# A change to a kernel

A Trainium2 kernel in raw Bass. Each change is traced through the code before it is run; then its result is given, and at the end why.

## The inputs

From the reference program:

~~~python
kernel_name = 'mk_pixart_seq_d4_seqx_r8_919e9a'
~~~

The reference program's inputs, by name, type and shape:

~~~text
x: float32 [8, 256, 128]
cond_1024: float32 [8, 128]
ctx_768: float32 [8, 1601, 96]
L0_xcond_ln1_w: float32 [128]
L0_xcond_ln1_b: float32 [128]
L0_xcond_g1_w: float32 [128, 128]
L0_xcond_g1_b: float32 [128]
L0_xcond_b1_w: float32 [128, 128]
L0_xcond_b1_b: float32 [128]
L0_xcond_ln2_w: float32 [128]
L0_xcond_ln2_b: float32 [128]
L0_xcond_g2_w: float32 [128, 128]
L0_xcond_g2_b: float32 [128]
L0_xcond_b2_w: float32 [128, 128]
L0_xcond_b2_b: float32 [128]
L0_xcond_sa_wq: float32 [128, 1024]
L0_xcond_sa_wkv: float32 [128, 2048]
L0_xcond_sa_wo: float32 [1024, 128]
L0_xcond_sa_bo: float32 [128]
L0_xcond_ca_lnc_w: float32 [96]
L0_xcond_ca_lnc_b: float32 [96]
L0_xcond_ca_wq: float32 [128, 1024]
L0_xcond_ca_wkv: float32 [96, 2048]
L0_xcond_ca_wo: float32 [1024, 128]
L0_xcond_ca_bo: float32 [128]
L0_xcond_ff_w1: float32 [128, 512]
L0_xcond_ff_b1: float32 [512]
L0_xcond_ff_w2: float32 [512, 128]
L0_xcond_ff_b2: float32 [128]
L1_xcond_W_ada: float32 [128, 768]
L1_xcond_b_ada: float32 [768]
L1_xcond_W_qkv: float32 [128, 384]
L1_xcond_b_qkv: float32 [384]
L1_xcond_W_proj: float32 [128, 128]
L1_xcond_b_proj: float32 [128]
L1_xcond_W_ctx: float32 [96, 128]
L1_xcond_b_ctx: float32 [128]
L1_xcond_W_q: float32 [128, 128]
L1_xcond_W_k: float32 [128, 128]
L1_xcond_W_v: float32 [128, 128]
L1_xcond_W_out: float32 [128, 128]
L1_xcond_b_out: float32 [128]
L1_xcond_W_fc1: float32 [128, 512]
L1_xcond_b_fc1: float32 [512]
L1_xcond_W_fc2: float32 [512, 128]
L1_xcond_b_fc2: float32 [128]
L2_xcond_n1_w: float32 [128, 256]
L2_xcond_n1_b: float32 [256]
L2_xcond_n2_w: float32 [128, 256]
L2_xcond_n2_b: float32 [256]
L2_xcond_n3_w: float32 [128, 256]
L2_xcond_n3_b: float32 [256]
L2_xcond_q1: float32 [128, 1024]
L2_xcond_k1: float32 [128, 1024]
L2_xcond_v1: float32 [128, 1024]
L2_xcond_o1_w: float32 [1024, 128]
L2_xcond_o1_b: float32 [128]
L2_xcond_q2: float32 [128, 1024]
L2_xcond_k2: float32 [96, 1024]
L2_xcond_v2: float32 [96, 1024]
L2_xcond_o2_w: float32 [1024, 128]
L2_xcond_o2_b: float32 [128]
L2_xcond_ff_w1: float32 [128, 1024]
L2_xcond_ff_b1: float32 [1024]
L2_xcond_ff_w2: float32 [512, 128]
L2_xcond_ff_b2: float32 [128]
L3_xcond_adaln_w: float32 [1152, 128]
L3_xcond_adaln_b: float32 [1152]
L3_xcond_qn_w: float32 [8]
L3_xcond_qn_b: float32 [8]
L3_xcond_kn_w: float32 [8]
L3_xcond_kn_b: float32 [8]
L3_xcond_ca_in_w: float32 [384, 128]
L3_xcond_ca_in_b: float32 [384]
L3_xcond_ca_out_w: float32 [128, 128]
L3_xcond_ca_out_b: float32 [128]
L3_xcond_cond_w: float32 [128, 96]
L3_xcond_cond_b: float32 [128]
L3_xcond_w1: float32 [512, 128]
L3_xcond_w3: float32 [512, 128]
L3_xcond_w2: float32 [128, 512]
~~~

## The kernel

This version passes the check below. Parts that the changes do not touch are left out, as marked.

~~~python
from contextlib import ExitStack
import concourse.bass as bass
from concourse import mybir
F32 = mybir.dt.float32
BF16 = mybir.dt.bfloat16
F16 = mybir.dt.float16
ALU = mybir.AluOpType
ACT = mybir.ActivationFunctionType
AX = mybir.AxisListType
P = 128
B, N, D = 8, 256, 128
M, DC = 1601, 96
H = 16
QT = N // P
CT = -(-M // P)
LAST = M - (CT - 1) * P
MP = CT * P
FF = 4
BANK = 512
RING, SCORES, PROBS = 3, 3, 4
EPS0, EPS1 = 1e-5, 1e-6
class Attention:
    def __init__(self, sub, wide, cross, rope=False, src=None, vbias=False):
        self.sub, self.wide, self.cross, self.rope = sub, wide, cross, rope
        self.src, self.vbias = src, vbias
        self.heads = 2 if wide else 4
        self.units = 2 * (H // self.heads)
        self.keys = M if cross else N
        self.kt = -(-self.keys // P)
# ... lines 30 to 35 left out
        self.ahead = not (cross and wide)
# ... lines 37 to 47 left out
        else:
            maxima = [("max", (h, None), 0) for h in range(self.heads)]
        if self.fold:
            maxima.append(("shift", 0, 0))
        jobs += maxima + vals if self.ahead else vals + maxima
        self.jobs = jobs
        kinds = [kind for kind, _, _ in jobs]
        self.last_max = len(kinds) - 1 - kinds[::-1].index("max")
        self.first_max = kinds.index("max")
        self.last_val = len(kinds) - 1 - kinds[::-1].index("val") if wide else None
        self.shift_job = kinds.index("shift") if self.fold else None
        pairs = [(h, h + 1) for h in range(0, self.heads, 2)]
        self.chunks = [[(h, t) for h in pair] for t in range(self.kt) for pair in pairs]
        self.per_tile = len(pairs)
        self.weigh = [[(h, c, m) for c in range(t * self.per_tile, (t + 1) * self.per_tile)
                       for m, (h, _) in enumerate(self.chunks[c])] for t in range(self.kt)]
        self.head = made = min(SCORES, len(self.chunks))
        self.steps = []
        for t in range(self.kt):
            self.steps.append(("values", t))
            upto = min((t + 1) * self.per_tile + SCORES, len(self.chunks))
            self.steps += [("scores", c) for c in range(made, upto)]
            made = max(made, upto)
    def last_like(self, c, slots):
        return len(self.chunks) - 1 - (len(self.chunks) - 1 - c) % slots
    def tiles_of(self, c):
        return c // self.per_tile + 1
    def cost(self, kind, i, k):
        if kind == "val":
            return 300
        if self.fold and kind == "op":
            return BANK // 2
        if kind == "max":
            return self.kc[k][1] if self.cross else BANK
        if kind == "shift":
            return 300
        w = (2 * N if self.wide else N) if i == 0 else self.kc[i - 1][1]
        if self.rope:
            return 4 * w if k else w
        return 2 * w
    def last_unit(self, u):
        n = self.units - 2 + u
        return n // 4, n % 4
    def rows(self, t):
        return min(P, self.keys - t * P)
    def sum_steps(self, c):
        return max(c, 1)
    def slot_uses(self, r):
        return len(self.jobs[r::RING])
WIDE = {0: Attention(0, True, False, rope=True), 1: Attention(1, True, True, rope=True),
        6: Attention(6, True, False), 7: Attention(7, True, True)}
NARROW = {3: Attention(3, False, False, vbias=True), 4: Attention(4, False, True, src=0),
          9: Attention(9, False, False), 10: Attention(10, False, True, src=1, vbias=True)}
ATT = {**WIDE, **NARROW}
FFN = {2: 0, 5: 1, 8: 2, 11: 3}
END = 12
NARROW_AT = {s: i for i, s in enumerate(NARROW)}
ATTS = [ATT[s] for s in sorted(ATT)]
def prelude(s):
# ... lines 107 to 113 left out
        hidden = 2 if FFN[s - 1] < 2 else 4
        out += [("ln", s - 1, 0)] + [("ff", s - 1, j) for j in range(hidden)] + [("ffout", s - 1, 0)]
    if s != END:
        out.append(("ln", s, 0))
    if s in NARROW and not NARROW[s].cross:
        out += [("val", s, j) for j in range(len(NARROW[s].vjobs))]
    if s == 9:
        out += [("hn", s, 0), ("hn", s, 1)]
    return out
LATENCY = {"ctx": 700, "gate": 700, "src": 500, "val": 900, "ln": 5000, "ff": 1200, "ffout": 1500, "hn": 4000}
def spread_over(t, costs):
    steps = len(t.steps)
    n = max(1, steps - (3 if not t.ahead else 1))
    total, at, due = sum(c for c, _ in costs), 0, []
    for c, wait in costs:
        due.append(at + wait)
        at += c
    cuts = [sum(d < total * i / n for d in due) for i in range(1, n)]
    return cuts + [len(costs)] * (steps - n + 1)
SQ, SK, SV, SQS, SKS, SO = 0, 256, 384, 512, 768, 896
STAGE = SO + P
NQ, NK, NO, NV = 0, 4 * P, 8 * P, 12 * P
NCOLS = 12 * P + 4 * 32
N_MOD = 27
C_MODB = 0
C_LNW = C_MODB + N_MOD
C_LNB = C_LNW + 12
C_CLNW = C_LNB + 12
C_CLNB = C_CLNW + 1
C_SRCB = C_CLNB + 1
C_FFB = C_SRCB + 2
C_QB = C_FFB + 4 * 8
C_KB = C_QB + 16
C_NEGK = C_KB + 16
C_NEGQ = C_NEGK + 1
C_HEAD = C_NEGQ + 1
C_COND = C_HEAD + 4
C_END = C_COND + B
R_OUT = 0
R_VB = 12
R_END = 16
R_PARTS = (0, 32, 64)
R_COLS = -(-R_END // 3) * P
K_ID, K_SEL, K_PART = 0, P, 2 * P
K_END = 3 * P
SHIFT = 64.0
# ... lines 160 to 162 left out
    def __init__(self, sem, of, credit=0):
        self.sem, self.credit = sem, credit
# ... lines 165 to 176 left out
    def pre(self, b, s, u, c):
        return b * self.total + (self.base["pre", s, u] + c + self.credit)
    def at(self, b, t, g, c=0):
        i, v = g
        ph = ("att", t.sub)
        inc = self.inc[ph]
        fixed = self.base[ph] + v * inc + c + self.credit
        if not isinstance(i, int):
            return b * self.total + i * (4 * inc) + (fixed + self.gap[ph])
        return b * self.total + (fixed + 4 * i * inc + (self.gap[ph] if (i, v) != (0, 0) else 0))
def build(nc, a):
    with ExitStack() as ctx:
        def sb(name, shape, dt=F32):
            return ctx.enter_context(nc.sbuf_tensor(name, shape, dt))
        def psum(name, shape):
            return ctx.enter_context(nc.psum_tensor(name, shape, F32))
        def sem(name):
            return ctx.enter_context(nc.semaphore(name))
# ... lines 195 to 250 left out
        o_raw = sb("o_raw", [P, N])
        o_inv = sb("o_inv", [P, N])
        attn = sb("attn", [P, 2, N])
# ... lines 254 to 264 left out
        o_acc = psum("o_acc", [P, BANK])
# ... lines 266 to 268 left out
        N_MOD_FIRST = 2 * CT
# ... lines 270 to 272 left out
        mod_scale = ff_g_flat[:, 0:12 * B].rearrange("p (m b) -> p m b", b=B)
        def units(per):
            def of(p):
                return per(ATT[p[1]]) if p[0] == "att" else 0
            return of
        def steps(kind, n=1, step=None):
            def of(p):
                if p[0] == "att":
                    return 0
                return n * sum(k == kind and step in (None, j) for k, _, j in prelude(p[1]))
            return of
        def ring_jobs(r):
            def of(p):
                if p[0] == "att":
                    return ATT[p[1]].slot_uses(r)
                return len(prelude(p[1])[r::RING])
            return of
        def pass_end(n):
            return lambda p: n if p == ("pre", END, 1) else 0
        def count(name, of, credit=0):
            return Count(sem(name), of, credit)
        job_full = count("job_full", lambda p: sum(ring_jobs(r)(p) for r in range(RING)))
        slot_free = [count(f"slot_free{r}", ring_jobs(r), 1) for r in range(RING)]
        op_ready = count("op_ready", units(lambda t: t.ops), 1)
        rope_sum = count("rope_sum", units(lambda t: t.ops if t.rope else 0), 1)
        rope_high = count("rope_high", units(lambda t: t.ops if t.rope else 0))
        q_split = count("q_split", units(lambda t: 0 if t.wide else 1))
        values_set = count("values_set", units(lambda t: 0 if t.wide else 1))
        max_ready = count("max_ready", units(lambda t: 1))
        shift_ready = count("shift_ready", units(lambda t: 0 if t.fold else 1))
        scores_full = count("scores_full", units(lambda t: len(t.chunks)))
        exp_done = count("exp_done", units(lambda t: len(t.chunks)), 1)
        av_done = count("av_done", units(lambda t: t.kt), 1)
        o_copied = count("o_copied", units(lambda t: 0 if t.wide else 1))
        sums_spread = count("sums_spread", units(lambda t: 0 if t.wide else 1))
        inv_ready = count("inv_ready", units(lambda t: 1))
        attn_ready = count("attn_ready", units(lambda t: 1), 1)
        weight_step = count("weight_step", units(lambda t: t.sum_steps(t.kt - 1) if t.wide else 0), 1)
        wide_sums = count("wide_sums", units(lambda t: 1 if t.wide else 0), 1)
        wide_projected = count("wide_projected", units(lambda t: 1 if t.wide else 0), 3)
        stage_used = count("stage_used", units(lambda t: 1 if t.wide else 0), 3)
        narrow_projected = count("narrow_projected", units(lambda t: 0 if t.wide else 1))
        stage_in = [count(f"stage_in{w}", units(lambda t: 4 if t.wide else 0)) for w in range(2)]
        wo_in = [count(f"wo_in{w}", units(lambda t: 4 if t.wide else 0)) for w in range(2)]
        x_in_done = count("x_in_done", pass_end(32))
        ctx_in_done = count("ctx_in_done", pass_end(64))
# ... lines 319 to 343 left out
        N_CONST = 10
        block = ctx.enter_context(nc.Block())
        def unit(t, n):
            return (n // 4, n % 4) if 0 <= n < t.units else None
        def is_first(g):
            return isinstance(g[0], int) and tuple(g) == (0, 0)
        def pre_items(s, u):
            return [("pre", s, u, m) for m in range(len(prelude(s)))]
        def job_items(t, g, kinds=("op", "val", "max", "shift")):
            return [("job", t, g, j) for j, (kind, _, _) in enumerate(t.jobs) if kind in kinds]
        def plan(t, g, n1, n2, nxt):
            steps = len(t.steps)
            if n1 is None or is_first(g):
                if n1 is None:
                    items = pre_items(nxt.sub if nxt else END, 0) + (job_items(nxt, (0, 0)) if nxt else [])
                else:
                    items = pre_items(t.sub, 1) + job_items(t, n1)
                    if t.ahead:
                        items += job_items(t, n2, ("op",))
                cuts = [0] * (steps - 1) + [len(items)]
            else:
                items = job_items(t, n1)
                if t.ahead:
                    items = job_items(t, n1, ("max", "shift", "val") if t.cross else ("val",))
                if t.ahead and n2 is not None:
                    items += job_items(t, n2, ("op",))
                cuts = [-(-len(items) * (n + 2) // (steps + 1)) for n in range(steps)]
            before = 0
            if t.cross:
                cuts = spread_over(t, [item_cost(one) for one in items])
                before = RING if items and items[0][0] == "job" else 0
                cuts = [max(before, c) for c in cuts]
            cuts = [0, before] + cuts
            return [items[a0:a1] for a0, a1 in zip(cuts, cuts[1:])]
        def item_cost(one):
            if one[0] == "pre":
                kind = prelude(one[1])[one[3]][0]
                return LATENCY[kind], LATENCY[kind] if kind in ("ln", "hn", "ffout") else 0
            t, j = one[1], one[3]
            cost = t.cost(*t.jobs[j])
            return cost, cost if t.jobs[j][0] == "shift" else 0
        def prepared(t, g, n1, nxt):
            if n1 is not None:
                return t, n1
            return (nxt, (0, 0)) if nxt else None
        def uses(eng, t, prev, nxt, one):
            def peeled(n):
                one(t, [unit(t, n + k) for k in range(-1, 3)], (prev, nxt))
# ... lines 392 to 398 left out
                def at(v):
                    return (i, v) if v < 4 else (i + 1, v - 4)
                for v in range(2, 6):
                    one(t, [at(v + k) for k in range(-1, 3)], (prev, nxt))
            for n in range(t.units - 2, t.units):
                peeled(n)
        def whole_pass(eng, item, start, one, end=lambda t: None):
            for it in pre_items(0, 0) + job_items(ATTS[0], (0, 0)):
                item(it)
            start(ATTS[0], (0, 0))
            for n, t in enumerate(ATTS):
                uses(eng, t, ATTS[n - 1] if n else None, ATTS[n + 1] if n + 1 < len(ATTS) else None, one)
            end(ATTS[-1])
            for it in pre_items(END, 1):
                item(it)
        def maxima_ahead(t, n2):
            return job_items(t, n2, ("max",)) if not t.cross and n2 is not None else []
        def keys_from(t, u):
            if not t.cross:
                return (n_t if t.sub == 9 else h_t)[:, u, :]
            if t.src is not None or t.sub == 1:
                return src_t[:, u, :]
            return ctx_t[:, u, :]
        def bias_row(r):
            p0, c0 = R_PARTS[r % 3], r // 3 * P
            return ones[p0:p0 + 1, :], rows[p0:p0 + 1, c0:c0 + P]
        def norms_before(s, m):
            return sum(kind == "ln" for kind, _, _ in prelude(s)[:m])
        def attention_before(s):
            return ATTS[-1] if s == END else ATTS[[t.sub for t in ATTS].index(s) - 1]
        def projected(t):
            return wide_projected if t.wide else narrow_projected
        @block.sync
        def _(sp):
            for dst, name in ((cols[:, :], "cols"), (rows[:, :], "rows"), (squares[:, :], "squares"),
                              (rope_cos[:, :], "rope_cos"), (rope_sin[:, :], "rope_sin"),
                              (narrow_w[:, :, :].rearrange("p a c -> p (a c)"), "narrow_w"),
                              (src_w[:, :, :].rearrange("p a c -> p (a c)"), "src_w"),
                              (ff1_w[:, :], "ff1_w")):
                sp.dma_start(dst, a[name]).then_inc(const_in, 16)
            mods = a["mod_w"].rearrange("p (m c) -> p m c", c=P)
            sp.dma_start(mod_w, mods[:, 0:N_MOD_FIRST, :]).then_inc(const_in, 16)
            sp.dma_start(mod_w_rest[:, 0:N_MOD - N_MOD_FIRST, :], mods[:, N_MOD_FIRST:, :]).then_inc(const_in, 16)
            sp.dma_start(ff2_w[:, :, :, :].rearrange("p l f d -> p (l f d)"), a["ff2_w"]).then_inc(const_in, 16)
            tokens = a["x"].rearrange("(b u) (t p) d -> b u p t d", u=2, p=P)
            context = a["ctx"].rearrange("(b u) m d -> b u m d", u=2)
            result = a["out"].rearrange("(b u) (t p) d -> b u p t d", u=2, p=P)
            def load(b):
                full = (CT - 1) * P
                for u in range(2):
                    sp.dma_start(x_in[:, u, :, :], tokens[b, u, :, :, :]).then_inc(x_in_done.sem, 16)
                for u in range(2):
                    sp.dma_start(ctx_in[:, u, 0:CT - 1, :], context[b, u, 0:full, :].rearrange("(t p) d -> p t d", p=P))\
                        .then_inc(ctx_in_done.sem, 16)
                    sp.dma_start(ctx_in[0:LAST, u, CT - 1, :], context[b, u, full:M, :]).then_inc(ctx_in_done.sem, 16)
            def weights(b, t):
                w = SO if t.rope else SQS
                blob = a[f"wide{t.sub}"]
                def one(i, slot):
                    sp.wait_ge(stage_used.sem, stage_used.at(b, t, (i, 2 * slot), -2))
                    sp.sem_inc(waited_sp, 1)
                    sp.dma_start(stage[:, slot, 0:w], blob[i * 2 + slot, :, 0:w]).then_inc(stage_in[slot].sem, 16)
                    sp.wait_ge(wide_projected.sem, wide_projected.at(b, t, (i, 2 * slot), -2))
                    sp.sem_inc(waited_sp, 1)
                    sp.dma_start(wo_stage[:, slot, :], blob[i * 2 + slot, :, w:w + P]).then_inc(wo_in[slot].sem, 16)
                one(0, 0)
                one(0, 1)
                with sp.Fori(1, t.units // 4) as i:
                    one(i, 0)
                    one(i, 1)
            def one_pass(b, more):
                for s in WIDE:
                    weights(b, WIDE[s])
                if more:
                    sp.wait_ge(job_full.sem, job_full.pre(b, 1, 1, 8))
                    sp.sem_inc(waited_sp, 1)
                    load(b + 1)
                for u in range(2):
                    sp.wait_ge(x_out_ready.sem, x_out_ready.pre(b, END, u, 1))
                    sp.sem_inc(waited_sp, 1)
                    sp.dma_start(result[b, u, :, :, :], x_out[:, u, :, :]).then_inc(x_out_sent.sem, 16)
                sp.wait_ge(x_out_sent.sem, x_out_sent.pre(b, END, 1, 16))
                sp.sem_inc(x_out_free.sem, 2)
            sp.sem_inc(x_out_free.sem, 2)
            load(0)
            with sp.Fori(0, B // 2 - 1) as b:
                one_pass(b, True)
            one_pass(B // 2 - 1, False)
        @block.gpsimd
        def _(pool):
# ... lines 489 to 498 left out
            def program(b):
                def item(one):
                    if one[0] != "pre":
                        return
                    _, sp, u, m = one
                    kind, s, j = prelude(sp)[m]
                    if kind == "ctx" and j == 0:
                        pool.wait_ge(ctx_mv_ready.sem, ctx_mv_ready.pre(b, sp, u, 1))
                        pool.tensor_tensor(ctx_var[:, :], ctx_mv[:, :, 1], eps0[:, 0:CT], ALU.add)\
                            .then_inc(ctx_var_ready.sem, 1)
                        pool.wait_ge(ctx_var_ready.sem, ctx_var_ready.pre(b, sp, u, 1))
                        pool.tensor_tensor(ctx_rstd[:, :], ctx_var[:, :], minus_half[:, 0:CT], ALU.pow)\
                            .then_inc(ctx_rstd_ready.sem, 1)
                    elif kind == "ln":
                        n = norms_before(sp, m) + 1
                        eps = eps0 if s // 3 in (0, 2) else eps1
                        pool.wait_ge(mv_ready.sem, mv_ready.pre(b, sp, u, n))
                        pool.tensor_tensor(var[:, :], mv[:, :, 1], eps[:, 0:QT], ALU.add).then_inc(var_ready.sem, 1)
                        pool.wait_ge(var_ready.sem, var_ready.pre(b, sp, u, n))
                        pool.tensor_tensor(rstd[:, :], var[:, :], minus_half[:, 0:QT], ALU.pow).then_inc(rstd_ready.sem, 1)
                    elif kind == "hn" and j == 0:
                        pool.wait_ge(hn_step.sem, hn_step.pre(b, sp, u, 4))
                        pool.tensor_tensor(hn_var[:, :], hn_var[:, :], eps1[:, :], ALU.add)\
                            .then_inc(hn_rstd_ready.sem, 1)
                        pool.wait_ge(hn_rstd_ready.sem, hn_rstd_ready.pre(b, sp, u, 1))
                        pool.tensor_tensor(hn_rstd[:, :], hn_var[:, :], minus_half[:, 0:32], ALU.pow)\
                            .then_inc(hn_rstd_ready.sem, 1)
                def add_weights(t, g, c):
# ... lines 527 to 531 left out
                    if c == 1:
                        pool.wait_ge(wide_sums.sem, wide_sums.at(b, t, g, 0))
                        before = probs[0:n, 0, :]
                    else:
# ... lines 536 to 538 left out
                def use(t, units_, around):
                    (_, g, n1, n2), nxt = units_, around[1]
                    if t.wide:
                        for c in range(t.head):
                            add_weights(t, g, c)
                    todo = plan(t, g, n1, n2, nxt)
                    for one in todo[0]:
                        item(one)
                    for (kind, c), items in zip(t.steps, todo[1:]):
                        if t.wide and kind == "scores":
                            add_weights(t, g, c)
                        for one in items:
                            item(one)
# ... lines 552 to 555 left out
        def _(pe):
            def mm(out, lhs, rhs, start, stop):
                return pe.matmul(out, lhs, rhs, start=start, stop=stop, skip_group_check=True)
# ... lines 559 to 570 left out
            def program(b):
                def stored(sp, u, m):
                    pe.wait_ge(slot_free[m % RING].sem, slot_free[m % RING].pre(b, sp, u, m // RING + 1))
# ... lines 574 to 638 left out
                def weight(t, g, col, n):
                    if t.wide:
                        return stage[0:n, g[1] // 2, col:col + P]
                    i = 2 * g[0] + g[1] // 2
                    base = {SQ: NQ, SK: NK}[col] + i * P
                    return narrow_w[0:n, NARROW_AT[t.sub], base:base + P]
# ... lines 645 to 688 left out
                def item(one):
                    (pre if one[0] == "pre" else job)(*one[1:])
# ... lines 691 to 712 left out
                                          qop[:, u, 2 * part + h, :], False, part == 1)
                    else:
                        last = mm(out, kop[:, u, g[1] // 2, k * P:k * P + n], qop[:, g[1], h0:h0 + 2, :], t.fold, True)
                    last.then_inc(scores_full.sem, 1)
                def weigh_values(t, g, k):
                    u = g[1] % 2
                    if k == 0:
                        if t.wide:
                            j = t.last_val
                            pe.wait_ge(slot_free[j % RING].sem, slot_free[j % RING].at(b, t, g, j // RING + 1))
                        else:
                            pe.wait_ge(values_set.sem, values_set.at(b, t, g, 1))
                        pe.wait_ge(attn_ready.sem, attn_ready.at(b, t, g, 0))
                    pe.wait_ge(exp_done.sem, exp_done.at(b, t, g, (k + 1) * t.per_tile))
                    n = t.rows(k)
                    for h, c, m in t.weigh[k]:
                        w = probs[0:n, c % PROBS, m * N:(m + 1) * N]
                        if t.wide:
                            vals, to = wide_v[0:n, u, k, h * 64:(h + 1) * 64], o_acc[h * 64:(h + 1) * 64, 0:N]
                        else:
                            vals, to = narrow_v[0:n, u, k, h, :], o_acc[h * 32:(h + 1) * 32, 0:N]
                        last = mm(to, vals, w, k == 0, k == t.kt - 1)
                    last.then_inc(av_done.sem, 1)
                def spread_sums(t, g):
                    if t.wide:
                        pe.wait_ge(weight_step.sem, weight_step.at(b, t, g, t.sum_steps(t.kt - 1)))
                        for h in range(2):
                            last = mm(o_acc[h * 64:(h + 1) * 64, N:2 * N], ones[:, 0:64], weight_sum[:, h, :], True, True)
                        last.then_inc(wide_sums.sem, 1)
                    else:
                        pe.wait_ge(o_copied.sem, o_copied.at(b, t, g, 1))
                        mm(o_acc[:, N:2 * N], sum_row, o_raw[:, :], True, True).then_inc(sums_spread.sem, 1)
                def init_y(t):
                    for u in range(2):
                        for q in range(QT):
                            mm(y_acc[:, u, q * P:(q + 1) * P], *bias_row(R_OUT + t.sub), u == 0 and q == 0, False)
                def project(t, g):
                    u = g[1] % 2
                    if is_first(g):
                        init_y(t)
                    if t.wide:
                        w = g[1] // 2
                        wo = wo_stage[:, w, :]
                        pe.wait_ge(wo_in[w].sem, wo_in[w].at(b, t, (g[0], 0), 16))
                    else:
                        gi = 2 * g[0] + g[1] // 2
                        wo = narrow_w[:, NARROW_AT[t.sub], NO + gi * P:NO + (gi + 1) * P]
                    pe.wait_ge(attn_ready.sem, attn_ready.at(b, t, g, 1))
                    for q in range(QT):
                        last = mm(y_acc[:, u, q * P:(q + 1) * P], attn[:, u, q * P:(q + 1) * P], wo, False, False)
                    last.then_inc(projected(t).sem, 1)
                def head(t, g, c):
                    if c < t.head:
                        make_scores(t, g, c)
                def start(t, g):
                    for c in range(t.head):
                        head(t, g, c)
                def use(t, units_, around):
                    (g0, g, n1, n2), (prev, nxt) = units_, around
                    todo = plan(t, g, n1, n2, nxt)
                    for one in todo[0]:
                        item(one)
                    if g0 is not None:
                        project(t, g0)
                    elif prev:
                        project(prev, prev.last_unit(1))
                    for (kind, c), items in zip(t.steps, todo[1:]):
                        (make_scores if kind == "scores" else weigh_values)(t, g, c)
                        for one in items:
                            item(one)
                    after = prepared(t, g, n1, nxt)
                    if after:
                        head(*after, 0)
                    spread_sums(t, g)
                    for c in range(1, SCORES):
                        if after:
                            head(*after, c)
                    for one in maxima_ahead(t, n2):
                        item(one)
                def end(t):
                    project(t, t.last_unit(1))
                whole_pass(pe, item, start, use, end)
            with pe.Fori(0, B // 2) as b:
                program(b)
        @block.scalar
        def _(act):
            act.sem_inc(exp_done.sem, 1)
            act.sem_inc(stage_used.sem, 3)
            act.wait_ge(const_in, 16 * (N_CONST + 1))
            act.activation(cond_silu, cols[:, C_COND:C_COND + B], ACT.Silu).then_inc(cond_ready, 1)
            def copy(out, src, **kw):
                return act.activation(out, src, ACT.Identity, **kw)
            def program(b):
                def store_values(t, u, r, j):
                    t0, nt = t.vjobs[j]
                    whole = sum(t.rows(t0 + m) == P for m in range(nt))
                    for m0, m1, n in ((0, whole, P), (whole, nt, t.rows(t0 + nt - 1))):
                        if m1 > m0:
                            last = copy(wide_v[0:n, u, t0 + m0:t0 + m1, :],
                                        ring[0:n, r, m0 * P:m1 * P].rearrange("p (m c) -> p m c", c=P))
                    return last
                def set_values(t, g):
                    u = g[1] % 2
                    done = {m % RING: m for m, (kind, _, _) in enumerate(prelude(t.sub)) if kind == "val"}
                    for r, m in done.items():
                        act.wait_ge(slot_free[r].sem, slot_free[r].pre(b, t.sub, u, m // RING + 1))
                    c0 = (2 * g[0] + g[1] // 2) * 32
                    for k0, k1, n in ((0, t.keys // P, P), (t.keys // P, t.kt, t.rows(t.kt - 1))):
                        if k1 > k0:
                            last = copy(narrow_v[0:n, u, k0:k1, :, 0:8],
                                        wide_v[0:n, u, k0:k1, c0:c0 + 32].rearrange("p m (h c) -> p m h c", c=8))
                    last.then_inc(values_set.sem, 1)
                def pre(sp, u, m):
                    kind, s, j = prelude(sp)[m]
                    if kind not in ("ctx", "src", "val", "ff") or (kind == "ff" and FFN[s] >= 2 and j % 2):
                        return
                    act.wait_ge(job_full.sem, job_full.pre(b, sp, u, m + 1))
                    out = ring[:, m % RING, :]
                    if kind == "ctx":
# ... lines 832 to 853 left out
                def job(t, g, j):
# ... lines 855 to 860 left out
                    if kind == "op" and t.rope:
                        act.wait_ge(rope_sum.sem, rope_sum.at(b, t, g, i + 1))
                        if i == 0:
                            last = copy(qop[:, u, 0:2, :].rearrange("p h n -> p (h n)"), raw[:, 0, :])
# ... lines 865 to 870 left out
                        return
                    act.wait_ge(job_full.sem, job_full.at(b, t, g, j + 1))
                    if kind == "shift":
                        for h in range(4):
# ... lines 875 to 877 left out
                    if kind == "op":
                        if i == 0:
                            act.wait_ge(op_ready.sem, op_ready.at(b, t, g, 0))
                        if i >= 2:
                            act.wait_ge(op_ready.sem, op_ready.at(b, t, g, i - 1))
                        a0, w = (0, 2 * N if t.wide else N) if i == 0 else t.kc[i - 1]
                        out = ring[:, r, 0:w]
# ... lines 885 to 900 left out
                def item(one):
                    (pre if one[0] == "pre" else job)(*one[1:])
                def exps(t, g, c):
                    act.wait_ge(scores_full.sem, scores_full.at(b, t, g, c + 1))
                    if c >= PROBS:
                        used, fewer = c - PROBS, (0, 0)
                    else:
                        used, fewer = t.last_like(c, PROBS), (t.kt, t.sum_steps(t.kt - 1))
                    if c < PROBS and is_first(g):
                        weighed = added = 0
                    else:
                        weighed, added = t.tiles_of(used) - fewer[0], t.sum_steps(used) - fewer[1]
                    act.wait_ge(av_done.sem, av_done.at(b, t, g, weighed))
                    if t.wide or (c < PROBS and is_first(g)):
                        act.wait_ge(weight_step.sem, weight_step.at(b, t, g, added))
                    n = t.rows(t.chunks[c][0][1])
                    act.activation(probs[0:n, c % PROBS, :], scores[0:n, c % SCORES, :], ACT.Exp, scale=t.scale)\
                        .then_inc(exp_done.sem, 1)
                def start(t, g):
                    for c in range(t.head):
                        exps(t, g, c)
                def use(t, units_, around):
                    (_, g, n1, n2), nxt = units_, around[1]
                    todo = plan(t, g, n1, n2, nxt)
                    for one in todo[0]:
                        item(one)
                    for (kind, c), items in zip(t.steps, todo[1:]):
                        if kind == "scores":
                            exps(t, g, c)
                        for one in items:
                            item(one)
                    if not t.wide:
                        act.wait_ge(av_done.sem, av_done.at(b, t, g, t.kt))
                        copy(o_raw[:, :], o_acc[:, 0:N]).then_inc(o_copied.sem, 1)
                    after = prepared(t, g, n1, nxt)
                    if after:
                        start(*after)
                    for one in maxima_ahead(t, n2):
                        item(one)
                whole_pass(act, item, start, use)
            with act.Fori(0, B // 2) as b:
                program(b)
        @block.vector
        def _(dve):
            for r in range(RING):
                dve.sem_inc(slot_free[r].sem, 1)
            dve.sem_inc(op_ready.sem, 1)
            dve.sem_inc(rope_sum.sem, 1)
            dve.sem_inc(attn_ready.sem, 1)
            dve.sem_inc(x_out_ready.sem, 2)
            dve.wait_ge(const_in, 16 * (N_CONST + 1))
            dve.wait_ge(init_done, 2)
            dve.tensor_copy(ident_bf[:, :], ident)
            def wide_cols(c, n):
                return cols[:, c:c + n].unsqueeze(2).broadcast_to([P, n, B])
# ... lines 956 to 959 left out
            dve.wait_ge(mod_step, 1)
            dve.tensor_scalar(mod_scale, mod_raw[:, 0:24:2, :], 1.0, None, ALU.add).then_inc(mod_step, 1)
            dve.wait_ge(mod_step, 2)
            dve.tensor_tensor(by_mod[:, 0:24:2, :], mod_scale, wide_cols(C_LNW, 12), ALU.mult)
            dve.tensor_copy(by_mod[:, 24:27, :], mod_raw[:, 24:27, :])
            dve.tensor_tensor(mod_scale, mod_scale, wide_cols(C_LNB, 12), ALU.mult).then_inc(mod_step, 1)
            dve.wait_ge(mod_step, 3)
            dve.tensor_tensor(by_mod[:, 1:24:2, :], mod_scale, mod_raw[:, 1:24:2, :], ALU.add).then_inc(mod_step, 1)
            dve.wait_ge(mod_step, 4)
            def program(b):
                def gate_of(u, s):
                    return gate_rows[:, u, s - 9, :].unsqueeze(1).broadcast_to([P, QT, P])
                def tokens(sp, u):
# ... lines 973 to 983 left out
                    if t.sub >= 9:
                        dve.tensor_tensor(xn[:, :, :], y, gate_of(u, t.sub), ALU.mult).then_inc(y_gated.sem, 1)
                        dve.wait_ge(y_gated.sem, y_gated.pre(b, sp, u, 1))
                        y = xn[:, :, :]
                    dve.tensor_tensor(to, to, y, ALU.add).then_inc(x_done.sem, 1)
                def layernorm(sp, u, m, s):
# ... lines 990 to 993 left out
                    else:
                        dve.wait_ge(slot_free[(m - 1) % RING].sem, slot_free[(m - 1) % RING].pre(b, sp, u, (m - 1) // RING + 1))
                    dve.sem_inc(waited_dve, 1)
                    for q in range(QT):
                        last = dve.bn_stats(stats[:, q, :], x[:, u, q, :])
                    last.then_inc(stat.sem, 1)
                    dve.wait_ge(stat.sem, stat.pre(b, sp, u, n))
                    dve.sem_inc(waited_dve, 1)
                    for q in range(QT):
                        last = dve.bn_aggr(mv[:, q, :], stats[:, q, :])
# ... lines 1004 to 1012 left out
                    dve.tensor_scalar(h_t[:, u, :], ring[:, m % RING, 0:N], ab[:, u, 2 * s:2 * s + 1],
                                      ab[:, u, 2 * s + 1:2 * s + 2], ALU.mult, ALU.add).then_inc(slot_free[m % RING].sem, 1)
                tiles = [(t, P if t < CT - 1 else LAST) for t in range(CT)]
                def context(sp, u, m, j):
                    if j == 0:
                        dve.wait_ge(ctx_in_done.sem, ctx_in_done.pre(b, END, 1, 64))
                        dve.sem_inc(waited_dve, 1)
                        for t, n in tiles:
                            last = dve.bn_stats(ctx_stats[0:n, t, :], ctx_in[0:n, u, t, :])
                        last.then_inc(ctx_stat.sem, 1)
                        dve.wait_ge(ctx_stat.sem, ctx_stat.pre(b, sp, u, 1))
                        dve.sem_inc(waited_dve, 1)
                        for t, n in tiles:
                            last = dve.bn_aggr(ctx_mv[0:n, t, :], ctx_stats[0:n, t, :])
# ... lines 1027 to 1036 left out
                def gate(sp, u, m):
                    dve.wait_ge(ab_ready.sem, ab_ready.pre(b, 0, 0, 1))
                    dve.tensor_tensor(gate_diag[:, :, :], ident.unsqueeze(1).broadcast_to([P, 3, P]),
                                      ab[:, u, 24:27].unsqueeze(2).broadcast_to([P, 3, P]), ALU.mult)\
                        .then_inc(diag_ready.sem, 1)
                    dve.wait_ge(job_full.sem, job_full.pre(b, sp, u, m + 1))
                    dve.tensor_copy(gate_rows[:, u, :, :], ring[:, m % RING, 0:3 * P].rearrange("p (a d) -> p a d", a=3))\
                        .then_inc(slot_free[m % RING].sem, 1)
                def headnorm(sp, u, m, j):
                    def step(n):
                        dve.wait_ge(hn_step.sem, hn_step.pre(b, sp, u, n))
                    def spread(v):
                        return v[:, :].unsqueeze(2).broadcast_to([P, 32, 8])
# ... lines 1050 to 1069 left out
                def feed_forward(sp, u, m, s, j):
                    if FFN[s] < 2 or j % 2 == 0:
                        return
                    dve.wait_ge(job_full.sem, job_full.pre(b, sp, u, m + 1))
                    dve.wait_ge(slot_free[(m - 1) % RING].sem, slot_free[(m - 1) % RING].pre(b, sp, u, (m - 1) // RING + 1))
                    for n in range(2):
                        c = j - 1 + n
                        col = C_FFB + FFN[s] * 8 + FF + c
                        last = dve.scalar_tensor_tensor(ff_h[:, c, :], ring[:, m % RING, n * N:(n + 1) * N],
                                                        cols[:, col:col + 1], ff_g[:, c, :], ALU.add, ALU.mult)
                    last.then_inc(slot_free[m % RING].sem, 1)
                def ff_output(sp, u, m, s):
                    r = m % RING
                    dve.wait_ge(job_full.sem, job_full.pre(b, sp, u, m + 1))
                    y = ring[:, r, 0:QT * D].rearrange("p (q d) -> p q d", q=QT)
                    if sp != END:
                        dve.tensor_tensor(x[:, u, :, :], x[:, u, :, :], y, ALU.add).then_inc(slot_free[r].sem, 1)
                        return
                    dve.tensor_tensor(xn[:, :, :], y, gate_of(u, s), ALU.mult).then_inc(slot_free[r].sem, 1)
                    dve.wait_ge(slot_free[r].sem, slot_free[r].pre(b, sp, u, m // RING + 1))
                    dve.wait_ge(x_out_free.sem, x_out_free.pre(b, END, u, -1))
                    dve.tensor_tensor(x_out[:, u, :, :], x[:, u, :, :], xn[:, :, :], ALU.add).then_inc(x_out_ready.sem, 1)
# ... lines 1092 to 1105 left out
                def columns(t, i):
                    return (0, 2 * N if t.wide else N) if i == 0 else t.kc[i - 1]
                def low_parts(t, g, i):
# ... lines 1109 to 1121 left out
                    elif i == 0:
                        dve.scalar_tensor_tensor(qsplit[:, :], high[:, 0, 0:w], cols[:, C_NEGQ:C_NEGQ + 1], v,
                                                 ALU.mult, ALU.add).then_inc(q_split.sem, 1)
                        dve.wait_ge(q_split.sem, q_split.at(b, t, g, 1))
                        for h in range(4):
# ... lines 1127 to 1132 left out
                def job(t, g, j):
# ... lines 1134 to 1142 left out
                    if kind == "max":
# ... lines 1144 to 1149 left out
                        else:
                            src, dst = ring[:, r, 0:w], max_part[:, u, 2 * h + q, k:k + 1]
                        dve.tensor_reduce(dst, src, AX.X, ALU.max).then_inc(slot_free[r].sem, 1)
                        return
                    if not t.rope:
# ... lines 1155 to 1162 left out
                    else:
                        dve.wait_ge(op_ready.sem, op_ready.at(b, t, g, max(i - 1, 0)))
                    table = rope_sin if k else rope_cos
                    tab, src = table[:, a0:a0 + w], ring[:, r, 0:w]
                    dst = raw_swap[:, 0:w] if k else v
                    if i == 0:
                        tab = table[:, 0:N].unsqueeze(1).broadcast_to([P, 2, N])
                        src = src.rearrange("p (h n) -> p h n", h=2)
                        dst = dst.rearrange("p (h n) -> p h n", h=2)
                    dve.tensor_tensor(dst, src, tab, ALU.mult).then_inc(slot_free[r].sem, 1)
                    if k == 0:
                        return
# ... lines 1175 to 1181 left out
                def item(one):
                    (pre if one[0] == "pre" else job)(*one[1:])
                def maxima(t, g, out):
                    nq = t.heads * QT
                    parts = len(t.kc) if t.cross else 1
                    j = t.last_max
                    dve.wait_ge(slot_free[j % RING].sem, slot_free[j % RING].at(b, t, g, j // RING + 1))
                    src = max_part[:, g[1] % 2, 0:nq, 0:parts].rearrange("p (h q) k -> p h q k", q=QT)
                    dve.tensor_reduce(out, src, AX.X, ALU.max, negate=True).then_inc(max_ready.sem, 1)
                def shifts(t, g):
                    if t.fold:
                        return
                    u = g[1] % 2
                    nq = t.heads * QT
                    maxima(t, g, max_neg[:, u, 0:nq].rearrange("p (h q) -> p h q", q=QT))
                    dve.wait_ge(max_ready.sem, max_ready.at(b, t, g, 1))
                    dve.tensor_tensor(shift[:, u, 0:t.heads, :].rearrange("p h (q k) -> p (h q) k", q=QT),
                                      ident_bf[:, :].unsqueeze(1).broadcast_to([P, nq, P]),
                                      max_neg[:, u, 0:nq].unsqueeze(2).broadcast_to([P, nq, P]), ALU.mult)\
                        .then_inc(shift_ready.sem, 1)
                def normalise(t, g):
                    u = g[1] % 2
                    made = wide_sums if t.wide else sums_spread
                    dve.wait_ge(made.sem, made.at(b, t, g, 1))
                    dve.reciprocal(o_inv[:, :], o_acc[:, N:2 * N]).then_inc(inv_ready.sem, 1)
                    dve.wait_ge(inv_ready.sem, inv_ready.at(b, t, g, 1))
                    dve.tensor_tensor(attn[:, u, :], o_acc[:, 0:N] if t.wide else o_raw[:, :], o_inv[:, :], ALU.mult)\
                        .then_inc(attn_ready.sem, 1)
                def use(t, units_, around):
                    (_, g, n1, n2), nxt = units_, around[1]
                    for items in plan(t, g, n1, n2, nxt):
                        for one in items:
                            item(one)
                    after = prepared(t, g, n1, nxt)
                    if after and (not t.ahead or n1 is None or is_first(g)):
                        shifts(*after)
                    normalise(t, g)
                    for one in maxima_ahead(t, n2):
                        item(one)
                    if maxima_ahead(t, n2):
                        shifts(t, n2)
# ... lines 1223 to 1225 left out
def _pad(w, n):
    import numpy as np
    out = np.zeros((n, *w.shape[1:]), np.float32)
    out[:w.shape[0]] = w
    return out
def _swapped(w):
    return w.reshape(w.shape[0], -1, 2)[:, :, ::-1].reshape(w.shape)
# ... lines 1233 to 1237 left out
        def twice(w, at):
            for h in range(2):
                one = w[:, g * P + h * 64:g * P + (h + 1) * 64]
                out[g, :, at + h * P:at + h * P + 64] = one
                out[g, :, at + h * P + 64:at + (h + 1) * P] = one
# ... lines 1243 to 1250 left out
def _spread(w):
    import numpy as np
    lead = w.shape[:-1]
    out = np.zeros((*lead, 4, 4, 4, 8), np.float32)
    out[..., 1:, :] = w.reshape(*lead, 4, 4, 1, 8)
    return out.reshape(*lead, 4, P)
def kernel(**inputs):
# ... lines 1258 to 1261 left out
    def w(layer, name):
        return i[f"L{layer}_xcond_{name}"]
# ... lines 1264 to 1279 left out
    def on_diagonal(v):
        out = np.zeros((P, P), f32)
        out[np.arange(P), np.arange(P)] = np.tile(v, H)
        return out
    narrow = [
        (qkv[:, 0:P], qkv_b[0:P], qkv[:, P:2 * P], qkv_b[P:2 * P], qkv[:, 2 * P:], qkv_b[2 * P:], w(1, "W_proj")),
        (w(1, "W_q"), zero, w(1, "W_k"), zero, w(1, "W_v"), zero, w(1, "W_out")),
        (on_diagonal(w(3, "qn_w")), np.tile(w(3, "qn_b"), H), on_diagonal(w(3, "kn_w")), np.tile(w(3, "kn_b"), H),
# ... lines 1288 to 1313 left out
    def set_row(r, bias):
        rows[R_PARTS[r % 3], r // 3 * P:(r // 3 + 1) * P] = bias
# ... lines 1316 to 1357 left out
    drams = {k: nc.dram_tensor(f"in_{k}", v.shape, mybir.dt.from_np(v.dtype), kind="ExternalInput").ap()
             for k, v in arrays.items()}
    drams["out"] = nc.dram_tensor("out", (B, N, D), F32, kind="ExternalOutput").ap()
# ... lines 1361 to 1364 left out
~~~

## The check

Each version is built for the chip and then run in the instruction-level simulator with its race detector on. The run must end, and the outputs must be finite and agree with the reference within bounds. A version can fail by a data race, a semaphore race, a deadlock, NaN or inf, wrong values, a read of memory that it has not written, or a refusal by the build. The simulator fills memory that was never written with NaN and refuses most reads of bytes that still belong to an earlier tile. The race detector takes semaphore waits and drains, with what follows from them, as order. Queue order serves between TensorE's matmuls and transposes, except in the row-tile case below; on another engine it does not order a compute instruction's write after an earlier compute instruction's read, whatever the distance. It also counts as data races, when nothing orders them, two engines on one PSUM bank and 32-partition quadrant, reads included; two matmuls from different row tiles of one tiling mode into one bank and quadrant; and two Pool instructions in which different Q7 cores both read or both write the same 16 partitions, the cores being counted from each operand's start partition. A wait on an engine's compute instruction covers its earlier compute instructions. Most reads of SBUF or PSUM bytes last written under another tensor's name are refused, padding included.

## Change 1, to the kernel above

~~~diff
--- before.py
+++ after.py
@@ -59,6 +59,7 @@
         pairs = [(h, h + 1) for h in range(0, self.heads, 2)]
         self.chunks = [[(h, t) for h in pair] for t in range(self.kt) for pair in pairs]
         self.per_tile = len(pairs)
+        self.late = 0 if not cross else 2
         self.weigh = [[(h, c, m) for c in range(t * self.per_tile, (t + 1) * self.per_tile)
                        for m, (h, _) in enumerate(self.chunks[c])] for t in range(self.kt)]
         self.head = made = min(SCORES, len(self.chunks))
@@ -74,13 +75,13 @@
         return c // self.per_tile + 1
     def cost(self, kind, i, k):
         if kind == "val":
-            return 300
+            return 400
         if self.fold and kind == "op":
-            return BANK // 2
+            return 330
         if kind == "max":
             return self.kc[k][1] if self.cross else BANK
         if kind == "shift":
-            return 300
+            return 400
         w = (2 * N if self.wide else N) if i == 0 else self.kc[i - 1][1]
         if self.rope:
             return 4 * w if k else w
@@ -123,7 +124,7 @@
 LATENCY = {"ctx": 700, "gate": 700, "src": 500, "val": 900, "ln": 5000, "ff": 1200, "ffout": 1500, "hn": 4000}
 def spread_over(t, costs):
     steps = len(t.steps)
-    n = max(1, steps - (3 if not t.ahead else 1))
+    n = max(1, steps - (5 if not t.ahead else 1))
     total, at, due = sum(c for c, _ in costs), 0, []
     for c, wait in costs:
         due.append(at + wait)
@@ -303,7 +304,7 @@
         scores_full = count("scores_full", units(lambda t: len(t.chunks)))
         exp_done = count("exp_done", units(lambda t: len(t.chunks)), 1)
         av_done = count("av_done", units(lambda t: t.kt), 1)
-        o_copied = count("o_copied", units(lambda t: 0 if t.wide else 1))
+        o_copied = count("o_copied", units(lambda t: 1), 1)
         sums_spread = count("sums_spread", units(lambda t: 0 if t.wide else 1))
         inv_ready = count("inv_ready", units(lambda t: 1))
         attn_ready = count("attn_ready", units(lambda t: 1), 1)
@@ -722,7 +723,7 @@
                             pe.wait_ge(slot_free[j % RING].sem, slot_free[j % RING].at(b, t, g, j // RING + 1))
                         else:
                             pe.wait_ge(values_set.sem, values_set.at(b, t, g, 1))
-                        pe.wait_ge(attn_ready.sem, attn_ready.at(b, t, g, 0))
+                        pe.wait_ge(o_copied.sem, o_copied.at(b, t, g, 0))
                     pe.wait_ge(exp_done.sem, exp_done.at(b, t, g, (k + 1) * t.per_tile))
                     n = t.rows(k)
                     for h, c, m in t.weigh[k]:
@@ -772,14 +773,14 @@
                     todo = plan(t, g, n1, n2, nxt)
                     for one in todo[0]:
                         item(one)
-                    if g0 is not None:
-                        project(t, g0)
-                    elif prev:
+                    if g0 is None and prev:
                         project(prev, prev.last_unit(1))
-                    for (kind, c), items in zip(t.steps, todo[1:]):
+                    for n, ((kind, c), items) in enumerate(zip(t.steps, todo[1:])):
                         (make_scores if kind == "scores" else weigh_values)(t, g, c)
                         for one in items:
                             item(one)
+                        if n == t.late and g0 is not None:
+                            project(t, g0)
                     after = prepared(t, g, n1, nxt)
                     if after:
                         head(*after, 0)
@@ -797,6 +798,7 @@
         @block.scalar
         def _(act):
             act.sem_inc(exp_done.sem, 1)
+            act.sem_inc(o_copied.sem, 1)
             act.sem_inc(stage_used.sem, 3)
             act.wait_ge(const_in, 16 * (N_CONST + 1))
             act.activation(cond_silu, cols[:, C_COND:C_COND + B], ACT.Silu).then_inc(cond_ready, 1)
@@ -929,9 +931,8 @@
                             exps(t, g, c)
                         for one in items:
                             item(one)
-                    if not t.wide:
-                        act.wait_ge(av_done.sem, av_done.at(b, t, g, t.kt))
-                        copy(o_raw[:, :], o_acc[:, 0:N]).then_inc(o_copied.sem, 1)
+                    act.wait_ge(av_done.sem, av_done.at(b, t, g, t.kt))
+                    copy(o_raw[:, :], o_acc[:, 0:N]).then_inc(o_copied.sem, 1)
                     after = prepared(t, g, n1, nxt)
                     if after:
                         start(*after)
@@ -1205,7 +1206,9 @@
                     dve.wait_ge(made.sem, made.at(b, t, g, 1))
                     dve.reciprocal(o_inv[:, :], o_acc[:, N:2 * N]).then_inc(inv_ready.sem, 1)
                     dve.wait_ge(inv_ready.sem, inv_ready.at(b, t, g, 1))
-                    dve.tensor_tensor(attn[:, u, :], o_acc[:, 0:N] if t.wide else o_raw[:, :], o_inv[:, :], ALU.mult)\
+                    if t.wide:
+                        dve.wait_ge(o_copied.sem, o_copied.at(b, t, g, 1))
+                    dve.tensor_tensor(attn[:, u, :], o_raw[:, :], o_inv[:, :], ALU.mult)\
                         .then_inc(attn_ready.sem, 1)
                 def use(t, units_, around):
                     (_, g, n1, n2), nxt = units_, around[1]
~~~

### Trace

1. The diff, hunk by hunk:
   - `self.late = 0 if not cross else 2`: a step index.
   - `cost`: val and shift go 300 to 400, folded op 256 to 330. Feeds only `spread_over`.
   - `spread_over`: `n` becomes steps-5 for the non-ahead (wide cross) case.
   - `o_copied`: one count per unit for every attention, credit 1 (it was narrow only, credit 0).
   - `weigh_values`, k == 0: the wait on `attn_ready ... 0` becomes a wait on `o_copied ... 0`. It guards PSUM bank `o_acc`.
   - PE `use`: `project(t, g0)` moves after step `late`.
   - ACT: a startup `sem_inc(o_copied.sem, 1)`; the copy `o_acc[:, 0:N]` to `o_raw` is now done for wide units too.
   - DVE `normalise`: wide waits on `o_copied ... 1` after the reciprocal, and reads `o_raw`.

2. Costs and cuts. All four compute engines call the same `plan`, so they cut alike. For wide cross, kt = ceil(1601/128) = 13 and heads = 2, so `per_tile` = 1 and there are 13 chunks. `head` = 3, which leaves 10 score steps plus 13 value steps, 23 in all. `n` goes from 20 to 18. The returned list has n-1 cuts plus steps-n+1 entries: 17+6 = 23. The length still matches `t.steps`.

3. Counter arithmetic for `o_copied`. At the first unit of a pass, b=0, base 0, c=0, credit 1, the target is 1. The startup increment supplies 1. After the first copy the value is 2, and `at(...,1)` = 2. Narrow `spread_sums` waits on `at(b,t,g,1)`, shifted by the same credit. Every unit now increments once, matching `units(lambda t: 1)`. The only incrementer after startup is ACT, so the counts agree.

4. Is `o_raw` overwritten before its reader is done? ACT's copy(U) waits for `av_done.at(b,t,g,t.kt)`. PE reaches the last values step of U after `project(t, g0)`: `late` 0 is before values 1 in self attention (kt = 2), and `late` 2 is before tile 12 in cross. `project` waits for `attn_ready.at(...,1)` of U-1, whose multiply read `o_raw`. At a first unit, `project(prev, ...)` runs before the loop; sub 0 has no `prev`, but `end` projects the last unit of each pass. That closes the write after read on `o_raw`.

5. `attn[:, u, :]` reuse. `normalise(U)` writes u = U%2, last read by project(U-2), which PE issued in use(U-1), and the write follows `wide_sums` or `sums_spread` of U. Closed by PE completing matmuls in order, as the Trainium skill's TensorE page states. The copy itself is legal: ScalarE reads PSUM fp32 and writes SBUF fp32, and `o_raw` is [128, 256], equal to `o_acc[:, 0:N]`.

6. `o_acc` is `psum("o_acc", [P, BANK])`: 512 fp32 = 2048 bytes, one bank. Columns 0:256 hold the weighted values and 256:512 the spread sums. Any two engines on it at once must be ordered, even on disjoint columns. Take a wide unit, sub 0, U = 0. kt = 2, two chunks, so `steps` = values 0, values 1. After values 1 (`av_done` +1):
   - ACT: `act.wait_ge(av_done.sem, ... t.kt)`, then `copy(o_raw[:, :], o_acc[:, 0:N])`, reading the bank on partitions 0-127.
   - PE: `head(*after, 0)`, then `spread_sums`. Its wide branch waits only on `weight_step ... t.sum_steps(t.kt - 1)`, then runs `mm(o_acc[h * 64:(h + 1) * 64, N:2 * N], ...)`.
   Does `weight_step` imply the copy? It comes from Pool's `add_weights`, which consumes probabilities announced by `exp_done`, and ACT issues those exponentials before the copy. Part of `add_weights` is left out. Its printed wait is on `wide_sums` at offset 0, that is, the earlier unit's sums. No printed line makes Pool wait for `o_copied`.

7. Could the intervening `head(*after, 0)` order it? `make_scores` is partly left out. Reuse of score slot 0 needs an exponential of unit U, which precedes the copy on ACT. The exponentials of U+1 come after the copy, but they need that very score. Operands and shifts of U+1 were prepared earlier: for sub 0, `shifts(t, n2)` ran in an earlier use. The narrow branch has `pe.wait_ge(o_copied.sem, ...)` before its matmul, and the wide branch has none. PE's write and ACT's read of the same bank and quadrants are therefore unordered.

8. DVE in the same wide unit: `dve.wait_ge(made.sem, ...)` on `wide_sums`, then `dve.reciprocal(o_inv[:, :], o_acc[:, N:2 * N])`. The new `o_copied` wait stands after the reciprocal, so ACT's read and DVE's read of the one bank are also unordered. The Trainium skill's PSUM page reports that ScalarE reads against VectorE reads on one bank and quadrant collide as well.

9. Next unit, middle trip, wide self: PE use(U+1) starts at `weigh_values(t, g, 0)`, as `todo[0]` is empty when `before` = 0. Its waits are `slot_free` of `last_val`, `o_copied` of U, and `exp_done`. Formerly `attn_ready ... 0` covered DVE's reciprocal of U. Now `project(t, g0)`, with its `attn_ready` wait, comes after step 0. In sub 0, the two `max` jobs issued after `spread_sums` fit among three ring slots freed by work DVE did before `normalise(U)`. The values matmuls with start=True can meet DVE's reciprocal on the bank. This is a third unordered pair, and in wide cross `late` = 2 leaves the same gap.

10. Deadlock check. ACT's copy needs `av_done`; `values` of U+1 needs the copy of U; `project(U)` needs `attn_ready(U)`, which needs `wide_sums` and `o_copied` of U, both produced without that project. No cycle shows. Numerically the columns are disjoint, so values need not be what fails first.

11. Ranking. First met is the wide unit of sub 0: ACT's new copy against PE's wide `spread_sums`, then against DVE's reciprocal. Both lack any wait in the printed lines, whatever the timing. The values of the next unit against the reciprocal come next. The forecast is a data race on the PSUM bank of `o_acc`.

Verdict before the run: it fails with a data race (chance of passing: 4 in 100).

### Result

The version failed with a data race.

~~~text
PsumBankConflict: PSUM bank conflict (core 0): PE WRITE(o_acc) and the earlier Activation READ(o_acc) both use PSUM bank 6, partitions 0-31, and nothing orders them: the earlier instruction is Activation instruction #17 and engine PE is only synchronized with Activation instructions through #16.
Prior Instruction I-16080 : ACT Activation wait:S[av_done]>=R[Activation_tmp_16077] out=[dt.float32@o_raw_set:[[256, 128], [1, 256]]] in=[dt.float32@o_acc_set:[[512, 128], [1, 256]], 0, 1, 0] func=ActivationFunctionType.Identity  update:S[o_copied]++1
Current Instruction I-2630 :  PE Matmult wait:S[weight_step]>=R[PE_tmp_2627] out=[dt.float32@o_acc_set+256:[[512, 64], [1, 256]]] in=[dt.float32@weight_sum_set:[[512, 128], [1, 256]], dt.float32@ones_set:[[128, 128], [1, 64]]] start_tensor_calc=True stop_tensor_calc=True tile_size=(128, 64) tile_position=(0, 0) 
~~~

## Trying a fix

Step 6 found it: Activation instruction #17 is the `o_copied` copy, and PE's matmul on bank 6 waits only for `weight_step`. A PE wait on `o_copied` closes that and step 8; an `inv_ready` wait before the next values closes step 9 without waiting for the multiply.

~~~diff
--- before.py
+++ after.py
@@ -307,5 +307,5 @@
         o_copied = count("o_copied", units(lambda t: 1), 1)
         sums_spread = count("sums_spread", units(lambda t: 0 if t.wide else 1))
-        inv_ready = count("inv_ready", units(lambda t: 1))
+        inv_ready = count("inv_ready", units(lambda t: 1), 1)
         attn_ready = count("attn_ready", units(lambda t: 1), 1)
         weight_step = count("weight_step", units(lambda t: t.sum_steps(t.kt - 1) if t.wide else 0), 1)
@@ -724,5 +724,5 @@
                         else:
                             pe.wait_ge(values_set.sem, values_set.at(b, t, g, 1))
-                        pe.wait_ge(o_copied.sem, o_copied.at(b, t, g, 0))
+                        pe.wait_ge(inv_ready.sem, inv_ready.at(b, t, g, 0))
                     pe.wait_ge(exp_done.sem, exp_done.at(b, t, g, (k + 1) * t.per_tile))
                     n = t.rows(k)
@@ -738,4 +738,5 @@
                     if t.wide:
                         pe.wait_ge(weight_step.sem, weight_step.at(b, t, g, t.sum_steps(t.kt - 1)))
+                        pe.wait_ge(o_copied.sem, o_copied.at(b, t, g, 1))
                         for h in range(2):
                             last = mm(o_acc[h * 64:(h + 1) * 64, N:2 * N], ones[:, 0:64], weight_sum[:, h, :], True, True)
@@ -949,4 +950,5 @@
             dve.sem_inc(rope_sum.sem, 1)
             dve.sem_inc(attn_ready.sem, 1)
+            dve.sem_inc(inv_ready.sem, 1)
             dve.sem_inc(x_out_ready.sem, 2)
             dve.wait_ge(const_in, 16 * (N_CONST + 1))
~~~

Each unit now uses `o_acc` in the order values, copy, sums, reciprocal, next values. PE has waited for `o_copied` before the sums, so `inv_ready` alone guards the next values. Its credit of 1 matches the startup increment. ACT's copy needs only `av_done`, so no cycle appears. The main remaining risk is the later `project`: a next-attention norm item placed before it in a cross unit would deadlock, though its 5000 latency likely keeps it behind. Chance of passing: 83 in 100.

The patched version passed the check.

The run confirms that the patched version passes the check; it was not run on a chip. The patch cures the fault and leaves the delayed `project` in place. It gives up any overlap of the wide sums with ACT's copy, and the next values now wait for the reciprocal, where the change asked only for the copy. The wide `o_copied` wait in `normalise` is now redundant. No run tested a hunk alone, so the need for the `inv_ready` hunks is not proven.

## Why change 1 failed

The deciding rule, in both the check and the Trainium skill's PSUM page, is bank × quadrant, not address. Before the change ACT did not read the bank in wide units. DVE read it after `wide_sums`, and `attn_ready` held back the next values. That page measures a TensorE write with a ScalarE read raising `PSUM_COLLISION` and corrupting reads on trn2, so a chip is exposed when the two overlap (not run).

The trace in hindsight. The forecast was right, by the real cause, and step 6 decided it.

Step 7 is false for its own example U = 0: "`shifts(t, n2)` ran in an earlier use". There `is_first(g)` makes DVE run `shifts(*after)` in that same use, for U+1. Those shifts still do not depend on the copy, so the finding stands.

Steps 6 and 7 partly rested on the left-out parts of `add_weights` and `make_scores`. The message settles that neither orders the copy. Step 8's ACT/DVE pair follows from printed waits, but no message shows it. Step 9's values/reciprocal pair fits the printed waits, but no message shows it either, and its points on the `max` jobs and on wide cross lean on the left-out PE `job`. The patched version orders both pairs: `wide_sums` now comes after the copy, and `inv_ready` comes before the next values.

To carry over. When an evacuating copy of a PSUM tile moves to another engine, list every access by another engine to the same bank and quadrants, disjoint columns included. For each one, find a wait, or a chain of waits, that orders it with the copy. For an access that must follow the copy, the chain has to cover the copy itself and not just earlier instructions of its engine.
